# A change to a kernel

A Trainium2 kernel in Tile. Each change is traced through the code before it is run; then its result is given, and at the end why.

## The inputs

The reference program's inputs, by name, type and shape:

~~~text
L0_attn_x: float32 [4, 2048, 256]
L0_attn_weight_qkv: float32 [256, 768]
L0_attn_out_w: float32 [256, 256]
L0_attn_out_b: float32 [256]
L0_ffn_W_r: float32 [256, 256]
L0_ffn_W_k: float32 [256, 256]
L0_ffn_W_v: float32 [256, 256]
L0_ffn_mu_r: float32 [256]
L0_ffn_mu_k: float32 [256]
~~~

## The kernel

This version passes the check below.

~~~python
import concourse.bass as bass
import concourse.tile as tile
from concourse import mybir
from concourse.masks import make_identity
F32 = mybir.dt.float32
F32R = mybir.dt.float32r
F16 = mybir.dt.float16
I32 = mybir.dt.int32
AF = mybir.ActivationFunctionType
ALU = mybir.AluOpType
AX = mybir.AxisListType
B, N, D = 4, 2048, 256
P = 128
CH = 512
NCH = N // CH
QB = 256
NBLK = N // QB
NG = B * NBLK
KT = N // P
EPS = 1e-5
PSC = 32768.0
XA = 8
XB = 6
def build(tc, x, wqT, wkT, wvT, owT, out_b, w_rT, w_kT, w_vT, mu_r, mu_k, out):
    nc = tc.nc
    cp = tc.alloc_tile_pool(name="cp", bufs=1)
    pool = tc.alloc_tile_pool(name="mp", bufs=1)
    ps_s = tc.alloc_tile_pool(name="ps_s", bufs=2, space=bass.MemoryType.PSUM)
    ps_z = tc.alloc_tile_pool(name="ps_z", bufs=1, space=bass.MemoryType.PSUM)
    ps_m = tc.alloc_tile_pool(name="ps_m", bufs=2, space=bass.MemoryType.PSUM)
    def new(shape, dt, tag, name, bufs):
        return pool.tile(shape, dt, tag=tag, name=name, bufs=bufs)
    def new_m(name, shape=(P, 2, QB)):
        return ps_m.tile(list(shape), F32, tag="m", name=name)
    ident = cp.tile([P, P], F32, name="ident")
    nhalf = cp.tile([P, P], F32, name="nhalf")
    bias_bc = cp.tile([P, D], F32, name="bias_bc")
    mu_rs = cp.tile([P, 2], F32, name="mu_rs")
    mu_ks = cp.tile([P, 2], F32, name="mu_ks")
    GH = cp.tile([P, 2, D], F16, name="GH")
    GL = cp.tile([P, 2, D], F16, name="GL")
    esc = cp.tile([P, 1], F32, name="esc")
    nesc = cp.tile([P, 1], F32, name="nesc")
    ones = cp.tile([1, P], F32, name="ones")
    sm = cp.tile([P, 8], F32, name="sm")
    def pair_r(name):
        return cp.tile([P, 2, D], F32R, name=name + "H"), cp.tile([P, 2, D], F32R, name=name + "L")
    Wvo, Wr, Wk, Wv = (pair_r(n) for n in ("Wvo", "Wr", "Wk", "Wv"))
    def mm_group(out_ap, pairs):
        for i, (l, r) in enumerate(pairs):
            nc.tensor.matmul(out_ap, l, r, start=(i == 0), stop=(i == len(pairs) - 1))
    def three(a, b):
        return ((a[0], b[0]), (a[0], b[1]), (a[1], b[0]))
    X, XT, TT, PTs, DEN, Z, CARRY, AS, E = {}, {}, {}, {}, {}, {}, {}, {}, {}
    def rows(t, g, n):
        b, q = divmod(g, N // n)
        return t[b, q * n:(q + 1) * n, :].rearrange("(j p) d -> p j d", p=P)
    def stats(src, name):
        n = src.shape[1]
        st = new([P, n, 6], F32, f"st{n}", "st" + name, 2)
        mv = new([P, n, 2], F32, f"mv{n}", "mv" + name, 6)
        for j in range(n):
            nc.vector.bn_stats(st[:, j, :], src[:, j, :])
        for j in range(n):
            nc.vector.bn_aggr(mv[:, j, :], st[:, j, :])
        ve = new([P, 2, n], F32, f"ve{n}", "ve" + name, 6)
        nc.vector.tensor_scalar(ve[:, 0, :], mv[:, :, 1], EPS, None, ALU.add)
        nc.vector.tensor_scalar(ve[:, 1, :], mv[:, :, 0], -1.0, None, ALU.mult)
        rs = new([P, n], F32, f"rs{n}", "rs" + name, 6)
        nc.gpsimd.tensor_tensor(rs, ve[:, 0, :], nhalf[:, 0:n], ALU.pow)
        nm = new([P, n], F32, f"nm{n}", "nm" + name, 6)
        nc.gpsimd.tensor_tensor(nm, ve[:, 1, :], rs, ALU.mult)
        return nm, rs
    def eng(e):
        return {"dve": nc.vector, "pool": nc.gpsimd}[e]
    def norm(e, dst, src, nm, rs, j):
        if e == "act":
            nc.scalar.activation(dst, src, AF.Identity, bias=nm[:, j:j + 1], scale=rs[:, j:j + 1])
        else:
            eng(e).tensor_scalar(dst, src, rs[:, j:j + 1], nm[:, j:j + 1], ALU.mult, ALU.add)
    def half(T, g, tag):
        if g % 2 == 0:
            T[g // 2] = new([P, 4, 3, P], F16, tag, f"{tag}{g // 2}", 8)
        return T[g // 2][:, 2 * (g % 2):2 * (g % 2) + 2]
    def a_load(g):
        AS[g] = {"x": new([P, 2, D], F32, "xa", f"xa{g}", XA)}
        nc.sync.dma_start(out=AS[g]["x"], in_=rows(x, g, QB))
    def a_stats(g):
        AS[g]["st"] = stats(AS[g]["x"], f"a{g}")
    def a_norm(g, e1="pool", e2="pool"):
        S = AS[g]
        nm, rs = S["st"]
        S["X"] = half(X, g, "X")
        for j in range(2):
            norm(e1, S["X"][:, j, 0:2, :].rearrange("p a d -> p (a d)"), S["x"][:, j, :], nm, rs, j)
        for j in range(2):
            xh = S["x"][:, j, P:D]
            norm(e2, xh, xh, nm, rs, j)
    def a_split(g, e="dve"):
        Xh = AS[g]["X"]
        eng(e).tensor_tensor(Xh[:, :, 2, :], AS[g]["x"][:, :, P:D], Xh[:, :, 1, :], ALU.subtract)
    def a_tr(g):
        nc.sync.dma_start_transpose(out=half(XT, g, "XT").rearrange("p j a t -> p (j a) t"),
                                    in_=AS.pop(g)["X"].rearrange("p j a d -> p (j a d)"))
    def t_mm(g):
        js = slice(2 * (g % 2), 2 * (g % 2) + 2)
        xl, xhH, xhL = (XT[g // 2][:, js, a, :] for a in range(3))
        ps = new_m(f"tps{g}")
        for m in range(2):
            ms = slice(m * P, (m + 1) * P)
            mm_group(ps[:, m, :], [(GH[:, 0, ms], xl), (GL[:, 0, ms], xl), (GH[:, 1, ms], xhH),
                                   (GL[:, 1, ms], xhH), (GH[:, 1, ms], xhL)])
        TT[g] = ps
    def t_hi(g):
        tH = new([P, 2, QB], F16, "tH", f"tH{g}", 2)
        nc.scalar.copy(tH, TT[g])
        TT[g] = (TT[g], tH)
    def t_lo(g):
        ps, tH = TT[g]
        tL = new([P, 2, QB], F16, "tL", f"tL{g}", 2)
        nc.vector.tensor_tensor(tL, ps, tH, ALU.subtract)
        TT[g] = (tH, tL)
    def s_mm(g, i, h, s):
        tH, tL = TT[g]
        qs = slice(i * P, (i + 1) * P)
        for k in range(2):
            xl, xhH, xhL = (XT[(g // NBLK) * NCH + 2 * h + k][:, :, a, :] for a in range(3))
            mm_group(s[:, k, :], [(tH[:, 0, qs], xl), (tL[:, 0, qs], xl), (tH[:, 1, qs], xhH),
                                  (tL[:, 1, qs], xhH), (tH[:, 1, qs], xhL)])
    def pv(g, kts):
        if kts[0] == 0:
            Z[g] = ps_z.tile([P, 2, 512], F32, tag="z", name=f"z{g}")
        z, PT = Z[g], PTs[g]
        z0, z1 = z[:, 0, 0:QB], z[:, 1, 0:QB]
        for kt in kts:
            xl, xhH, xhL = (X[(g // NBLK) * NCH + kt // 4][:, kt % 4, a, :] for a in range(3))
            pH, pL = PT[:, kt // 8, kt % 8, :], PT[:, kt // 8, 8 + kt % 8, :]
            first, last = kt == 0, kt == KT - 1
            nc.tensor.matmul(z0, xl, pH, start=first, stop=False)
            nc.tensor.matmul(z0, xl, pL, start=False, stop=last)
            nc.tensor.matmul(z1, xhH, pH, start=first, stop=False)
            nc.tensor.matmul(z1, xhH, pL, start=False, stop=False)
            nc.tensor.matmul(z1, xhL, pH, start=False, stop=last)
    def hl_pair(name):
        return new([P, 2, QB], F32R, "H", "H" + name, 3), new([P, 2, QB], F32R, "L", "L" + name, 3)
    def tok_mm(ps, A, W):
        for j in range(2):
            ts = slice(j * P, (j + 1) * P)
            mm_group(ps[:, j, :], [(a[:, c, ts], w[:, c, :]) for c in range(2) for a, w in three(A, W)])
    class Block:
        def __init__(self, g):
            self.g = g
            self.q = g % NBLK
        def t(self, tag, bufs=2, dt=F32):
            return new([P, 2, QB], dt, tag, f"{tag}{self.g}_", bufs)
        def load(self):
            self.x = self.t("x", XB)
            nc.sync.dma_start(out=self.x, in_=rows(x, self.g, QB))
        def zout(self):
            z = Z[self.g][:, :, 0:QB]
            H, L = Z[self.g] = hl_pair(f"z{self.g}")
            nc.scalar.copy(H, z)
            nc.vector.tensor_tensor(L, z, H.bitcast(F32), ALU.subtract)
        def proj(self):
            self.ps = new_m(f"op{self.g}")
            tok_mm(self.ps, Z.pop(self.g), Wvo)
        def y_ln2(self):
            g = self.g
            dn = DEN[g]
            ds = new([P, 2], F32, "ds", f"ds{g}", 2)
            nc.vector.tensor_tensor(ds, dn[:, :, 0], dn[:, :, 1], ALU.add)
            nc.vector.tensor_scalar(ds, ds, PSC, None, ALU.mult)
            rd = new([P, 2], F32, "rd", f"rd{g}", 2)
            nc.vector.reciprocal(rd, ds)
            self.y = self.t("y")
            for j in range(2):
                nc.vector.scalar_tensor_tensor(self.y[:, j, :], self.ps[:, j, :], rd[:, j:j + 1], bias_bc,
                                               ALU.mult, ALU.add)
            self.st = stats(self.y, f"b{g}")
        def x1(self):
            nm, rs = self.st
            for j in range(2):
                norm("act", self.y[:, j, :], self.y[:, j, :], nm, rs, j)
            nc.gpsimd.tensor_tensor(self.x, self.x, self.y, ALU.add)
        def ln3(self):
            self.st = stats(self.x, f"c{self.g}")
        def h_norm(self):
            nm, rs = self.st
            self.h = self.t("h")
            for j in range(2):
                norm("act", self.h[:, j, :], self.x[:, j, :], nm, rs, j)
        def h_tr(self):
            self.ps = new_m(f"ht{self.g}")
            for c in range(2):
                for j in range(2):
                    nc.tensor.transpose(self.ps[:, c, j * P:(j + 1) * P], self.h[:, j, c * P:(c + 1) * P], ident)
        def h_out(self):
            g = self.g
            self.hT = hT = new([P, 2, QB + 1], F32, "hT", f"hT{g}", 2)
            if self.q == 0:
                nc.gpsimd.memset(hT[:, :, 0:1], 0.0)
            else:
                nc.gpsimd.tensor_copy(hT[:, :, 0:1], E[g - 1].hT[:, :, QB:QB + 1])
            nc.scalar.copy(hT[:, :, 1:QB + 1], self.ps)
            self.dd = self.t("dd", 1)
            nc.gpsimd.tensor_tensor(self.dd, hT[:, :, 1:QB + 1], hT[:, :, 0:QB], ALU.subtract)
        def mix(self, nm, mu):
            m = self.t("m" + nm, 1)
            for c in range(2):
                nc.vector.scalar_tensor_tensor(m[:, c, :], self.dd[:, c, :], mu[:, c:c + 1],
                                               self.hT[:, c, 0:QB], ALU.mult, ALU.add)
            return m
        def mixes(self):
            self.mk, self.mr = self.mix("k", mu_ks), self.mix("r", mu_rs)
        def split(self, nm, m):
            H, L = hl_pair(f"{nm}{self.g}")
            nc.scalar.copy(H, m)
            nc.gpsimd.tensor_tensor(L, m, H.bitcast(F32), ALU.subtract)
            return H, L
        def splits(self):
            self.k, self.r = self.split("k", self.mk), self.split("r", self.mr)
        def k_mm(self):
            self.ps = new_m(f"k{self.g}")
            for m in range(2):
                ms = slice(m * P, (m + 1) * P)
                mm_group(self.ps[:, m, :], [(w[:, c, ms], a[:, c, :]) for c in range(2) for w, a in three(Wk, self.k)])
        def k_act(self):
            self.ka = ka = self.t("ka", 1)
            self.kas = hl_pair(f"ka{self.g}")
            nc.scalar.activation(ka, self.ps, AF.Relu)
            nc.vector.scalar_tensor_tensor(ka, self.ps, 0.0, ka, ALU.max, ALU.mult)
            nc.scalar.copy(self.kas[0], ka)
        def k_lo(self):
            H, L = self.kas
            nc.vector.tensor_tensor(L, self.ka, H.bitcast(F32), ALU.subtract)
        def r_mm(self):
            self.ps = new_m(f"r{self.g}")
            tok_mm(self.ps, self.r, Wr)
        def r_act(self):
            self.th = self.t("th", 1)
            nc.scalar.activation(self.th, self.ps, AF.Tanh, scale=0.5)
        def o_mm(self):
            self.ps = new_m(f"o{self.g}")
            tok_mm(self.ps, self.kas, Wv)
        def y4(self):
            self.y = self.t("y4")
            nc.vector.scalar_tensor_tensor(self.y, self.th, 1.0, self.ps, ALU.add, ALU.mult)
        def ln4(self):
            self.st = stats(self.y, f"d{self.g}")
        def fin(self):
            nm, rs = self.st
            for j in range(2):
                norm("act", self.y[:, j, :], self.y[:, j, :], nm, rs, j)
            nc.gpsimd.tensor_tensor(self.x, self.x, self.y, ALU.add)
        def store(self):
            nc.sync.dma_start(out=rows(out, self.g, QB), in_=self.x)
    srcs = {"wq": wqT, "wk": wkT, "wv": wvT, "ow": owT, "w_k": w_kT, "w_r": w_rT, "w_v": w_vT}
    tags = {"wq": ("mk", 1), "wk": ("mr", 1), "wv": ("h", 2), "ow": ("y", 2), "w_k": ("ka", 1), "w_r": ("th", 1),
            "w_v": ("y4", 2), "w16": ("x", XB), "wvo": ("dd", 1)}
    W = {}
    def scratch(k):
        tag, bufs = tags[k]
        W[k] = new([P, 2, D], F32, tag, "scr_" + k, bufs)
    def w_load(eng_q, *ks):
        for k in ks:
            scratch(k)
            eng_q.dma_start(out=W[k], in_=srcs[k].rearrange("(c p) d -> p c d", p=P))
    def low(k, n, copy):
        w16 = W["w16"].rearrange("p c d -> p (c d)").bitcast(F16).rearrange("p (a c d) -> p a c d", a=4, c=2)[:, n]
        copy(w16, W[k][:, :, 0:P])
        copy(W[k][:, :, 0:P], w16)
    def outer(ps, a, b):
        for c in range(2):
            mm_group(ps[:, c, :], [(a[:, e, c * P:(c + 1) * P], b[:, e, :]) for e in range(2)])
    def split_w(src, pair):
        nc.scalar.copy(pair[0], src)
        nc.vector.tensor_tensor(pair[1], src, pair[0].bitcast(F32), ALU.subtract)
    def g_scale(gps):
        gm, gb, p2, rp = (sm[:, i:i + 1] for i in range(4))
        gmx = sm[0:1, 4:5]
        nc.vector.tensor_reduce(gm, gps, AX.XY, ALU.max, apply_absolute_value=True)
        mt = new_m("mt", (1, P))
        nc.tensor.transpose(mt, gm, ident)
        yield
        nc.vector.tensor_reduce(gmx, mt, AX.X, ALU.max)
        gbp = new_m("gbp", (P, 1))
        nc.tensor.matmul(gbp, ones, gmx, start=True, stop=True)
        yield
        nc.vector.tensor_scalar(gb, gbp, 2.0 ** -100, None, ALU.max)
        nc.vector.tensor_scalar(p2.bitcast(I32), gb.bitcast(I32), 0x7F800000, None, ALU.bitwise_and)
        nc.vector.reciprocal(rp, p2)
        nc.vector.tensor_scalar(rp, rp, 64.0, None, ALU.mult)
        nc.scalar.activation(GH, gps, AF.Copy, scale=rp)
        yield
        nc.vector.scalar_tensor_tensor(GL, gps, rp, GH, ALU.mult, ALU.subtract)
        nc.vector.tensor_scalar(esc, p2, 1.0 / 1024.0, None, ALU.mult)
        nc.vector.tensor_scalar(nesc, p2, -1.0 / 1024.0, None, ALU.mult)
        yield
    def head():
        nc.gpsimd.memset(nhalf, -0.5)
        nc.scalar.activation(ones, nhalf[0:1, :], AF.Copy, scale=-2.0)
        make_identity(nc, ident)
        scratch("w16")
        w_load(nc.sync, "wq")
        w_load(nc.scalar, "wk")
        for g in range(NBLK):
            a_load(g)
        low("wq", 0, nc.scalar.copy)
        low("wk", 1, nc.scalar.copy)
        gps = new_m("gps")
        outer(gps, W["wq"], W["wk"])
        gs = g_scale(gps)
        def n1(g):
            a_norm(g, "act", "pool" if g in POOLED else "dve")
        def n2(g):
            a_split(g, "pool" if g in POOLED else "dve")
            a_tr(g)
        POOLED = (2, 4, 6)
        a_stats(0)
        a_stats(1)
        n1(0)
        a_stats(2)
        n2(0)
        n1(1)
        next(gs)
        n2(1)
        a_stats(3)
        n1(2)
        n2(2)
        next(gs)
        a_stats(4)
        n1(3)
        next(gs)
        n2(3)
        a_stats(5)
        n1(4)
        next(gs)
        t_mm(0)
        n2(4)
        a_stats(6)
        n1(5)
        t_hi(0)
        n2(5)
        a_stats(7)
        t_lo(0)
        n1(6)
        n2(6)
        n1(7)
        n2(7)
        w_load(nc.sync, "wv", "ow", "w_k", "w_r", "w_v")
        nc.sync.dma_start(out=bias_bc, in_=out_b.partition_broadcast(P))
        nc.sync.dma_start(out=mu_ks, in_=mu_k.rearrange("(c p) -> p c", p=P))
        nc.sync.dma_start(out=mu_rs, in_=mu_r.rearrange("(c p) -> p c", p=P))
        low("wv", 2, nc.scalar.copy)
        a_load(NBLK)
    def rest_1():
        scratch("wvo")
        nc.scalar.copy(W["wvo"], W["vps"])
        split_w(W["wvo"], Wvo)
    def rest_2():
        split_w(W["w_k"], Wk)
        split_w(W["w_r"], Wr)
    def rest_3():
        nc.vector.tensor_scalar(W["w_v"], W["w_v"], 0.5, None, ALU.mult)
        split_w(W["w_v"], Wv)
    def hooks(it, i):
        e0, e1, e2, e3 = (E.get(it - d) for d in (2, 3, 4, 5))
        w1, pa, ms, w3, pb, end = [], [], [], [], [], []
        def on(e, lst, *names):
            if e is not None:
                lst += [getattr(e, n) for n in names]
        if i == 0:
            on(e0, w1, "zout")
            on(e3, w1, "y4")
            on(e1, w1, "h_norm")
            on(e0, pa, "proj")
            on(e1, pa, "h_tr")
            on(e1, ms, "h_out")
            on(e0, w3, "y_ln2")
            on(e3, w3, "ln4")
            on(e2, pb, "k_mm")
        else:
            on(e2, w1, "k_act")
            on(e0, w1, "x1")
            on(e3, w1, "fin")
            on(e2, pa, "r_mm")
            on(e2, ms, "r_act")
            on(e2, w3, "k_lo")
            on(e1, w3, "mixes")
            on(e0, w3, "ln3")
            on(e2, pb, "o_mm")
            on(e1, end, "splits")
            on(e3, end, "store")
            on(E.get(it - 1), end, "load")
            if 1 <= it < NG - 1:
                pa.insert(0, lambda: t_mm(it + 1))
                ms.insert(0, lambda: t_hi(it + 1))
                w3.insert(0, lambda: t_lo(it + 1))
        if it == 1:
            pb.append(rest_2 if i else rest_1)
        elif it == 2 and i == 0:
            pb.append(rest_3)
        b, q = divmod(it, NBLK)
        s = 2 * q + i
        for j in range(NBLK):
            g = (b + 1) * NBLK + j
            s0 = 2 * j if j < NBLK - 1 else 2 * j - 1
            for gg, s1 in ((g, s0), (g + NBLK, s0 + 2 * NBLK)):
                if NBLK <= gg < NG:
                    k = s - s1
                    if k == -1:
                        end.append(lambda g=gg: a_load(g))
                    elif k == 0:
                        w3.append(lambda g=gg: a_stats(g))
                    elif k == 1:
                        w1.append(lambda g=gg: a_norm(g))
                        w3.append(lambda g=gg: a_split(g))
                        end.append(lambda g=gg: a_tr(g))
        return w1, pa, ms, w3, pb, end
    def run(fs):
        for f in fs:
            f()
    class Scores:
        def __init__(self, g, i):
            self.g, self.i, self.n = g, i, f"{g}_{i}"
            if i == 0:
                E[g] = Block(g)
                PTs[g] = new([P, 2, KT, QB], F16, "PT", f"PT{g}", 2)
                DEN[g] = new([P, 2, 2], F32, "den", f"den{g}", 3)
            self.mx = new([P, 2], F32, "mx", f"mx{self.n}", 3)
            self.s, self.p, self.hl = [None] * 2, [None] * 2, [None] * 2
        def mm(self, h, pl=ps_s, tag="s"):
            self.s[h] = pl.tile([P, 2, 512], F32, tag=tag, name=f"s{self.n}_{h}")
            s_mm(self.g, self.i, h, self.s[h])
        def max(self, h):
            nc.vector.tensor_reduce(self.mx[:, h:h + 1], self.s[h], AX.XY, ALU.max)
        def bias(self):
            self.bb = new([P, 1], F32, "bb", f"bb{self.n}", 3)
            nc.vector.tensor_scalar(self.bb, self.mx[:, 0:1], self.mx[:, 1:2], nesc, ALU.max, ALU.mult)
        def exp(self, h):
            self.p[h] = new([P, 1024], F32, "p", f"p{self.n}_{h}", 3)
            nc.scalar.activation(self.p[h], self.s[h].rearrange("p a q -> p (a q)"), AF.Exp, bias=self.bb, scale=esc,
                                 accum_out=DEN[self.g][:, self.i, h:h + 1])
        def hi(self, h):
            self.hl[h] = new([P, 2, 1024], F16, "hl", f"hl{self.n}_{h}", 3)
            nc.scalar.activation(self.hl[h][:, 0, :], self.p[h], AF.Copy, scale=PSC)
        def lo(self, h):
            hl = self.hl[h]
            nc.vector.scalar_tensor_tensor(hl[:, 1, :], self.p[h], PSC, hl[:, 0, :], ALU.mult, ALU.subtract)
            nc.sync.dma_start_transpose(out=PTs[self.g][:, h, :, self.i * P:(self.i + 1) * P],
                                        in_=hl.rearrange("p a k -> p (a k)"))
    def first():
        s0, s1 = Scores(0, 0), Scores(0, 1)
        h0, h1 = hooks(0, 0), hooks(0, 1)
        s0.mm(0)
        s0.mm(1)
        t_mm(1)
        s1.mm(0, ps_z, "z")
        W["vps"] = new_m("vps")
        outer(W["vps"], W["wv"], W["ow"])
        s1.mm(1)
        s0.max(0)
        s0.max(1)
        s0.bias()
        s1.max(0)
        for h in range(2):
            s0.exp(h)
            s0.hi(h)
        t_hi(1)
        s0.lo(0)
        s1.max(1)
        s1.bias()
        s0.lo(1)
        t_lo(1)
        for h in range(2):
            s1.exp(h)
            s1.hi(h)
            s1.lo(h)
        for fs in h0 + h1:
            run(fs)
    def step(it, i):
        w1, pa, ms, w3, pb, end = hooks(it, i)
        run(w1)
        if it < NG:
            sc = Scores(it, i)
            for h in range(2):
                sc.mm(h)
                sc.max(h)
            sc.bias()
            for h in range(2):
                sc.exp(h)
        run(pa)
        if 1 <= it <= NG:
            pv(it - 1, range(8 * i, 8 * i + 8))
        run(ms)
        run(w3)
        run(pb)
        if it < NG:
            for h in range(2):
                sc.hi(h)
                sc.lo(h)
        run(end)
    with tc.manual_schedule():
        head()
        first()
        for it in range(1, NG + 6):
            for i in range(2):
                step(it, i)
    for pl in (ps_m, ps_z, ps_s, pool, cp):
        pl.release()
def kernel(**inputs):
    import numpy as np
    import concourse.bacc as _bacc
    from concourse.bass_utils import run_bass_kernel_spmd as _run
    a = {k[3:]: np.asarray(v) for k, v in inputs.items()}
    S = D // 4
    def roll(v, ax):
        return np.roll(v, S, axis=ax)
    def cc(v):
        return np.ascontiguousarray(v)
    wT = roll(a["attn_weight_qkv"].T, 1)
    arrays = {
        "x": cc(roll(a["attn_x"], 2)),
        "wqT": cc(wT[0:D]), "wkT": cc(wT[D:2 * D]), "wvT": cc(wT[2 * D:3 * D]),
        "owT": cc(roll(a["attn_out_w"].T, 1)),
        "out_b": cc(roll(a["attn_out_b"], 0)),
        "w_rT": cc(roll(roll(a["ffn_W_r"].T, 0), 1)),
        "w_kT": cc(roll(roll(a["ffn_W_k"].T, 0), 1)),
        "w_vT": cc(roll(roll(a["ffn_W_v"].T, 0), 1)),
        "mu_r": cc(roll(a["ffn_mu_r"], 0)),
        "mu_k": cc(roll(a["ffn_mu_k"], 0)),
    }
    nc = _bacc.Bacc("TRN2", target_bir_lowering=False, num_devices=1)
    ins = {}
    feed = {}
    for k, v in arrays.items():
        ins[k] = nc.dram_tensor(f"in_{k}_dram", v.shape, mybir.dt.from_np(v.dtype), kind="ExternalInput").ap()
        feed[f"in_{k}_dram"] = v
    out = nc.dram_tensor("out_0_dram", (B, N, D), F32, kind="ExternalOutput").ap()
    with tile.TileContext(nc) as tc:
        build(tc, out=out, **ins)
    r = _run(nc, [feed], core_ids=[0])
    return np.ascontiguousarray(np.roll(r.results[0]["out_0_dram"], -S, axis=2))
~~~

## The check

Each version is built for the chip and then run in the instruction-level simulator with its race detector on. The run must end, and the outputs must be finite and agree with the reference within bounds. A version can fail by a data race, a semaphore race, a deadlock, NaN or inf, wrong values, a read of memory that it has not written, or a refusal by the build. The simulator fills memory that was never written with NaN and refuses most reads of bytes that still belong to an earlier tile. Tile gives a tile its slot at its first write; tiles of one tag take their slots in the order in which the code first writes them, while other ready work may be reordered; a deadlock over slots is found when the kernel is built.

## Change 1, to the kernel above

~~~diff
--- before.py
+++ after.py
@@ -20,7 +20,7 @@
 EPS = 1e-5
 PSC = 32768.0
 XA = 8
-XB = 6
+XB = 7
 def build(tc, x, wqT, wkT, wvT, owT, out_b, w_rT, w_kT, w_vT, mu_r, mu_k, out):
     nc = tc.nc
     cp = tc.alloc_tile_pool(name="cp", bufs=1)
@@ -127,22 +127,20 @@
             xl, xhH, xhL = (XT[(g // NBLK) * NCH + 2 * h + k][:, :, a, :] for a in range(3))
             mm_group(s[:, k, :], [(tH[:, 0, qs], xl), (tL[:, 0, qs], xl), (tH[:, 1, qs], xhH),
                                   (tL[:, 1, qs], xhH), (tH[:, 1, qs], xhL)])
-    def pv(g, kts):
-        if kts[0] == 0:
+    def pv(g, kts, cs=(0, 1)):
+        if g not in Z:
             Z[g] = ps_z.tile([P, 2, 512], F32, tag="z", name=f"z{g}")
         z, PT = Z[g], PTs[g]
-        z0, z1 = z[:, 0, 0:QB], z[:, 1, 0:QB]
         for kt in kts:
             xl, xhH, xhL = (X[(g // NBLK) * NCH + kt // 4][:, kt % 4, a, :] for a in range(3))
             pH, pL = PT[:, kt // 8, kt % 8, :], PT[:, kt // 8, 8 + kt % 8, :]
-            first, last = kt == 0, kt == KT - 1
-            nc.tensor.matmul(z0, xl, pH, start=first, stop=False)
-            nc.tensor.matmul(z0, xl, pL, start=False, stop=last)
-            nc.tensor.matmul(z1, xhH, pH, start=first, stop=False)
-            nc.tensor.matmul(z1, xhH, pL, start=False, stop=False)
-            nc.tensor.matmul(z1, xhL, pH, start=False, stop=last)
+            for c in cs:
+                prs = ((xhH, pH), (xhH, pL), (xhL, pH)) if c else ((xl, pH), (xl, pL))
+                for n, (a, p) in enumerate(prs):
+                    nc.tensor.matmul(z[:, c, 0:QB], a, p, start=(kt == 0 and n == 0),
+                                     stop=(kt == KT - 1 and n == len(prs) - 1))
     def hl_pair(name):
-        return new([P, 2, QB], F32R, "H", "H" + name, 3), new([P, 2, QB], F32R, "L", "L" + name, 3)
+        return new([P, 2, QB], F32R, "H", "H" + name, 5), new([P, 2, QB], F32R, "L", "L" + name, 5)
     def tok_mm(ps, A, W):
         for j in range(2):
             ts = slice(j * P, (j + 1) * P)
@@ -156,14 +154,15 @@
         def load(self):
             self.x = self.t("x", XB)
             nc.sync.dma_start(out=self.x, in_=rows(x, self.g, QB))
-        def zout(self):
-            z = Z[self.g][:, :, 0:QB]
-            H, L = Z[self.g] = hl_pair(f"z{self.g}")
-            nc.scalar.copy(H, z)
-            nc.vector.tensor_tensor(L, z, H.bitcast(F32), ALU.subtract)
+        def zout(self, cs=slice(0, 2)):
+            if cs.start == 0:
+                self.z = hl_pair(f"z{self.g}")
+            (H, L), z = self.z, Z[self.g][:, cs, 0:QB]
+            nc.scalar.copy(H[:, cs, :], z)
+            nc.vector.tensor_tensor(L[:, cs, :], z, H[:, cs, :].bitcast(F32), ALU.subtract)
         def proj(self):
             self.ps = new_m(f"op{self.g}")
-            tok_mm(self.ps, Z.pop(self.g), Wvo)
+            tok_mm(self.ps, self.z, Wvo)
         def y_ln2(self):
             g = self.g
             dn = DEN[g]
@@ -177,24 +176,24 @@
                 nc.vector.scalar_tensor_tensor(self.y[:, j, :], self.ps[:, j, :], rd[:, j:j + 1], bias_bc,
                                                ALU.mult, ALU.add)
             self.st = stats(self.y, f"b{g}")
-        def x1(self):
+        def x1(self, ns=("act", "act"), e="pool"):
             nm, rs = self.st
             for j in range(2):
-                norm("act", self.y[:, j, :], self.y[:, j, :], nm, rs, j)
-            nc.gpsimd.tensor_tensor(self.x, self.x, self.y, ALU.add)
+                norm(ns[j], self.y[:, j, :], self.y[:, j, :], nm, rs, j)
+            eng(e).tensor_tensor(self.x, self.x, self.y, ALU.add)
         def ln3(self):
             self.st = stats(self.x, f"c{self.g}")
-        def h_norm(self):
+        def h_norm(self, ns=("act", "act")):
             nm, rs = self.st
             self.h = self.t("h")
             for j in range(2):
-                norm("act", self.h[:, j, :], self.x[:, j, :], nm, rs, j)
+                norm(ns[j], self.h[:, j, :], self.x[:, j, :], nm, rs, j)
         def h_tr(self):
             self.ps = new_m(f"ht{self.g}")
             for c in range(2):
                 for j in range(2):
                     nc.tensor.transpose(self.ps[:, c, j * P:(j + 1) * P], self.h[:, j, c * P:(c + 1) * P], ident)
-        def h_out(self):
+        def h_out(self, e="pool"):
             g = self.g
             self.hT = hT = new([P, 2, QB + 1], F32, "hT", f"hT{g}", 2)
             if self.q == 0:
@@ -203,19 +202,23 @@
                 nc.gpsimd.tensor_copy(hT[:, :, 0:1], E[g - 1].hT[:, :, QB:QB + 1])
             nc.scalar.copy(hT[:, :, 1:QB + 1], self.ps)
             self.dd = self.t("dd", 1)
-            nc.gpsimd.tensor_tensor(self.dd, hT[:, :, 1:QB + 1], hT[:, :, 0:QB], ALU.subtract)
+            eng(e).tensor_tensor(self.dd, hT[:, :, 1:QB + 1], hT[:, :, 0:QB], ALU.subtract)
         def mix(self, nm, mu):
             m = self.t("m" + nm, 1)
             for c in range(2):
                 nc.vector.scalar_tensor_tensor(m[:, c, :], self.dd[:, c, :], mu[:, c:c + 1],
                                                self.hT[:, c, 0:QB], ALU.mult, ALU.add)
             return m
+        def k_mix(self):
+            self.k = self.split("k", self.mix("k", mu_ks), "dve")
+        def r_mix(self):
+            self.r = self.split("r", self.mix("r", mu_rs), "pool")
         def mixes(self):
             self.mk, self.mr = self.mix("k", mu_ks), self.mix("r", mu_rs)
-        def split(self, nm, m):
+        def split(self, nm, m, e="pool"):
             H, L = hl_pair(f"{nm}{self.g}")
             nc.scalar.copy(H, m)
-            nc.gpsimd.tensor_tensor(L, m, H.bitcast(F32), ALU.subtract)
+            eng(e).tensor_tensor(L, m, H.bitcast(F32), ALU.subtract)
             return H, L
         def splits(self):
             self.k, self.r = self.split("k", self.mk), self.split("r", self.mr)
@@ -247,11 +250,8 @@
             nc.vector.scalar_tensor_tensor(self.y, self.th, 1.0, self.ps, ALU.add, ALU.mult)
         def ln4(self):
             self.st = stats(self.y, f"d{self.g}")
-        def fin(self):
-            nm, rs = self.st
-            for j in range(2):
-                norm("act", self.y[:, j, :], self.y[:, j, :], nm, rs, j)
-            nc.gpsimd.tensor_tensor(self.x, self.x, self.y, ALU.add)
+        def fin(self, **kw):
+            self.x1(**kw)
         def store(self):
             nc.sync.dma_start(out=rows(out, self.g, QB), in_=self.x)
     srcs = {"wq": wqT, "wk": wkT, "wv": wvT, "ow": owT, "w_k": w_kT, "w_r": w_rT, "w_v": w_vT}
@@ -391,7 +391,7 @@
             on(e2, pb, "o_mm")
             on(e1, end, "splits")
             on(e3, end, "store")
-            on(E.get(it - 1), end, "load")
+            on(E.get(it), end, "load")
             if 1 <= it < NG - 1:
                 pa.insert(0, lambda: t_mm(it + 1))
                 ms.insert(0, lambda: t_hi(it + 1))
@@ -405,7 +405,7 @@
         for j in range(NBLK):
             g = (b + 1) * NBLK + j
             s0 = 2 * j if j < NBLK - 1 else 2 * j - 1
-            for gg, s1 in ((g, s0), (g + NBLK, s0 + 2 * NBLK)):
+            for gg, s1 in ((g, s0 + (g == NBLK)), (g + NBLK, s0 + 2 * NBLK)):
                 if NBLK <= gg < NG:
                     k = s - s1
                     if k == -1:
@@ -480,6 +480,7 @@
             run(fs)
     def step(it, i):
         w1, pa, ms, w3, pb, end = hooks(it, i)
+        last = (it, i) == (NG - 1, 1)
         run(w1)
         if it < NG:
             sc = Scores(it, i)
@@ -489,23 +490,103 @@
             sc.bias()
             for h in range(2):
                 sc.exp(h)
+                if last:
+                    sc.hi(h)
+                    sc.lo(h)
         run(pa)
         if 1 <= it <= NG:
             pv(it - 1, range(8 * i, 8 * i + 8))
         run(ms)
         run(w3)
         run(pb)
-        if it < NG:
+        if not last:
             for h in range(2):
                 sc.hi(h)
                 sc.lo(h)
         run(end)
+    def tail():
+        e27, e28, e29, e30, e31 = (E[g] for g in range(NG - 5, NG))
+        mid, lo, hi = ("dve", "act"), slice(0, 1), slice(1, 2)
+        g = NG - 1
+        e30.zout()
+        e30.proj()
+        e30.y_ln2()
+        e29.h_norm()
+        e29.h_tr()
+        e29.h_out()
+        e28.k_mm()
+        e28.k_act()
+        e28.r_mm()
+        e28.r_act()
+        e28.k_lo()
+        e27.y4()
+        e30.x1(e="dve")
+        e30.ln3()
+        e27.ln4()
+        pv(g, range(KT), (0,))
+        e29.mixes()
+        e29.splits()
+        e28.o_mm()
+        e27.fin()
+        e27.store()
+        e31.zout(lo)
+        e30.h_norm(mid)
+        e30.h_tr()
+        pv(g, range(KT), (1,))
+        e28.y4()
+        e30.h_out("dve")
+        e28.ln4()
+        e30.k_mix()
+        e30.r_mix()
+        e28.fin()
+        e28.store()
+        e31.zout(hi)
+        e31.proj()
+        e31.y_ln2()
+        e29.k_mm()
+        e29.k_act()
+        e29.r_mm()
+        e29.r_act()
+        e31.x1(mid, "dve")
+        e31.ln3()
+        e29.k_lo()
+        e29.o_mm()
+        e30.k_mm()
+        e31.h_norm(mid)
+        e31.h_tr()
+        e30.k_act()
+        e31.h_out("dve")
+        e31.k_mix()
+        e30.r_mm()
+        e30.r_act()
+        e30.k_lo()
+        e31.r_mix()
+        e31.k_mm()
+        e30.o_mm()
+        e29.y4()
+        e31.k_act()
+        e31.k_lo()
+        e29.ln4()
+        e31.r_mm()
+        e31.r_act()
+        e31.o_mm()
+        e30.y4()
+        e29.fin()
+        e29.store()
+        e30.ln4()
+        e31.y4()
+        e31.ln4()
+        e30.fin(ns=mid)
+        e30.store()
+        e31.fin(ns=mid, e="dve")
+        e31.store()
     with tc.manual_schedule():
         head()
         first()
-        for it in range(1, NG + 6):
+        for it in range(1, NG):
             for i in range(2):
                 step(it, i)
+        tail()
     for pl in (ps_m, ps_z, ps_s, pool, cp):
         pl.release()
 def kernel(**inputs):
~~~

### Trace

1. Hunks, in order.
 - `XB = 7`: tag x gains one slot.
 - `pv`: takes `cs`, and creates z on `g not in Z`.
 - `hl_pair`: tags H and L go from 3 to 5 slots.
 - `zout`/`proj`: the pair moves to `self.z`, with optional halves.
 - `x1`, `h_norm`, `h_out`, `split`: engine arguments; `k_mix`, `r_mix` are new; `fin` calls `x1`.
 - `hooks`: x is loaded for `E.get(it)`; g=8's slot is shifted by one.
 - `step`: the last step does `hi`/`lo` early.
 - `tail` replaces iterations 32 to 37.

2. Space. Growth is 2048 (x) + 4096 (H) + 4096 (L) = 10240 bytes.
 - cp: ident 512, nhalf 512, bias_bc 1024, GH and GL 2048, ones 512, eight weights 16384, five small ones at 32 = 160. Sum 21152.
 - mp: x 14336, xa 16384, X and XT 49152, tH and tL 4096, H and L 20480, PT 32768, p 12288, hl 12288, y and h 8192, hT 2×2080 = 4160, dd/mk/mr/ka/th 10240, y4 4096, statistics 128+768, den/mx/bb 288, ds/rd 128. Sum 189792.
 - Total 210944. The Trainium skill's SBUF page gives 224 − 16, about 208 KiB. It fits with about 1,900 bytes spare. PSUM is unchanged: 4 + 2 + 2 banks.

3. `pv` arithmetic. For kt=0, c=0 issues (xl,pH) with start, then (xl,pL); c=1 issues three with start only at n=0. At kt=15 stop falls on n=1 or n=2. This is the old sequence. For g=30, kts 0..7 creates z30 and 8..15 finds it in Z. `zout` no longer overwrites `Z[g]`, and `proj` reads `self.z`, which `zout` sets because `slice(0, 2).start == 0`.

4. Could the split z for g=31 clear or collide? z is [P,2,512] fp32, so c=0 and c=1 are separate 2 KiB banks. `e31.zout(lo)` reads bank 0 after all c=0 matmuls, while the second `pv` writes bank 1. The PSUM page confines `first_mm` to the output's own bank. `zout(hi)` uses the existing H, L and follows the c=1 matmuls. Both halves are written before `proj`.

5. Loads of x. `hooks(0,1)` runs after `Scores(0,0)` made E[0], so `E.get(0)` exists; it=31 loads E[31]. Each block loads once. At step (it,1) `store` of it−5 comes before `load` of it. Live blocks are at most six, plus w16 early; w16's last use is `low("wv", 2, ...)` in head, so block 6 finds a slot.

6. Shift for g=8. s1 becomes 1, so at s=0, k=−1 appends `a_load(8)`, though head still ends in `a_load(NBLK)`. Is the double load a fault? `AS[8]` is replaced by a second xa tile. The first has only its DMA write, after which it can be released; slots of xa0 and following were released by `a_split`. `h0` runs its load before `h1` runs `a_stats(8)`, and `a_norm(8)` comes at s=2, before `a_norm(9)` at s=3, so `half` has X[4]. XT[4] is ready long before `t_mm(8)` at it=7. Wasteful, not wrong.

7. Last step. At (31,1) `exp(0)`, `hi(0)`, `lo(0)`, `exp(1)`, ... produce PT31 once; `if not last` skips the second pass. Every remaining `it` is below NG, so `sc` exists.

8. Stage coverage at the start of the tail: (31,0) and (31,1) have finished E26; E27 through `o_mm`; E28 through `splits`; E29 through `ln3`; `pv(30)` complete. The tail continues: E27 y4/ln4/fin/store, E28 from `k_mm`, E29 from `h_norm`, E30 from `zout`, E31 from `pv`. Each block's stages are in order, and `self.ps` is consumed before it is reassigned: `e30.h_out` precedes `e30.k_mm`, and `r_act` precedes `o_mm`.

9. th has one slot, and `e28.r_act` comes before `e27.y4`, which reads th27. Deadlock? ACT holds th28's write until `e27.y4` on DVE. DVE's earlier entries are the subtraction of `e30.zout()`, `y_ln2`, the k_act product and `k_lo`; the ACT results these need (zout, Relu, kas copy) precede `r_act`. `y4` also needs o27, already issued. DVE gets through and releases th27.

10. Same pattern at `e30.r_act` before `e29.y4`. PSUM tag m holds o29 and r30, so `e31.k_mm` waits. DVE before `e29.y4`: `e31.k_mix` (its H copy is before r_act on ACT), `e30.k_lo`, and the product of `e31.r_mix`. None needs k31 or ACT work behind r_act; r_mix's H copy feeds only Pool and PE. `e29.y4` frees o29 and th29. Third case: `e31.r_act` before `e30.y4`, with o30 and r31 held and `e31.o_mm` waiting. DVE before it: k_act31, `e31.k_lo`, `e29.ln4`; all free of th31 and o31. No cycle.

11. Other m waits: at `e31.h_tr`, o29 and k30 are held. k30 is released by `e30.k_act`, on ACT and DVE after `e31.h_norm`, neither needing ht31. During `e29.h_tr`, o27 holds one slot and the other rotates through op30, ht29, k28, r28, each consumed before the DVE or ACT entry that blocks. That relies on slots coming from a free pool, as Tile's allocator does.

12. H and L: live at the peak are k29, r29, z31, k30, r30: five, exactly the slots. `proj(31)` then frees z31, and `e29.k_mm` frees k29 before ka29 is written. Later at most three or four are live.

13. One-slot tags. dd29 is used by `mixes` before `e30.h_out`; dd30 by `r_mix` before `e31.h_out`. ka29 is read by `e29.k_lo` before `e30.k_act`; ka30 by `e30.k_lo` before `e31.k_act`. hT31 needs a slot freed by hT29, whose last read is `e30.h_out`'s column copy. y4: `e28.fin` precedes `e29.y4`, and `e29.fin` precedes `e31.y4`. At most a handful of the six statistics slots are live.

14. Operands: DVE `tensor_scalar` with two [P,1] fp32 scalars, and DVE adds and subtracts on SBUF, all start at partition 0. Pool receives no PSUM operand.

15. Weighing: no fault was found. The riskiest new access is th28's write before th27's last read; `e27.y4()` on DVE, independent of that write, closes it. Residual risks are the margin of about 1,900 bytes and the builder's treatment of these waits. A pass is forecast.

Verdict before the run: it passes the check (chance of passing: 85 in 100).

### Result

The version passed the check.

## Why change 1 passed

A near version deadlocked:

~~~text
DeadlockException: Deadlock detected!
Tile Hk30_11001 (needed by I-11003, InstTensorCopy from kernel.py::220) is waiting for a slot of tag 'H' of pool 'mp' (bufs=3); all of that tag's slots are held by Hk29_10893, Hr29_10897, Hz31_10918.
If the tiles on a line above must be live at the same time, raise bufs= for their tag or give some of them another tag.
  line 621, in kernel: with tile.TileContext(nc) as tc:
~~~

From that version to this one:

~~~diff
--- before.py
+++ after.py
@@ -141,5 +141,5 @@
                                      stop=(kt == KT - 1 and n == len(prs) - 1))
     def hl_pair(name):
-        return new([P, 2, QB], F32R, "H", "H" + name, 3), new([P, 2, QB], F32R, "L", "L" + name, 3)
+        return new([P, 2, QB], F32R, "H", "H" + name, 5), new([P, 2, QB], F32R, "L", "L" + name, 5)
     def tok_mm(ps, A, W):
         for j in range(2):
@@ -572,9 +572,9 @@
         e31.o_mm()
         e30.y4()
+        e29.fin()
+        e29.store()
         e30.ln4()
         e31.y4()
         e31.ln4()
-        e29.fin()
-        e29.store()
         e30.fin(ns=mid)
         e30.store()
~~~

The near version broke on the slots of tag H. Before `e30.k_mix()` writes Hk30, the tiles Hk29 and Hr29 from `e29.splits()` and Hz31 from `e31.zout(lo)` are all unread by their matmuls. `e30.r_mix()` then adds Hr30, so five tiles are live, and `hl_pair` in this version gives five slots.

With 3 slots the near version's message names exactly those holders: Hk29, Hr29 and Hz31, with Hk30 waiting. The code shows why none could leave. Hk30's first write is `nc.scalar.copy(H, m)` on the scalar queue. `e31.zout(hi)`, which completes Hz31, puts its copy later on that queue, so `e31.proj()` cannot run. `e29.k_mm()` and `e29.r_mm()`, which would free Hk29 and Hr29, stand behind `proj` on the tensor queue.

With five slots both copies proceed, `proj` frees Hz31, and `e29.k_mm()` frees Hk29 before `e29.k_act()` needs a slot for ka29. The diff's other hunk concerns tag y4, which the message does not name. Tag y4 has two slots, so block 31's y4 tile waits for block 29's; in the near version the Pool add of `e29.fin()` stood behind the Pool work of `e31.ln4()`, which needs `e31.y4()`. With `e29.fin()` moved up, that cycle is gone too; no run shown tests it alone. The deciding rule, that a tile waits at its first write until a slot of its tag is released, comes from the check's text and the message. The order on each queue comes from the code.

On a chip. No chip run of this version is shown, and a pass in the simulator leaves that open.

The trace in hindsight. Step 12 decided it: it lists k29, r29, z31, k30 and r30 against five slots, and the recount agrees, as does its release by `e31.proj()` and `e29.k_mm()`. One clause is false: step 11 counts r28 among the tiles consumed before the entry that blocks, yet its reader `e28.r_act()` is that entry, waiting for th27. This does no harm, since `e27.y4()` frees th27 without needing r28 or the next tile of tag m, o28. Step 13's order of `e29.fin()` before `e31.y4()` is what the diff's second hunk supplies. The totals 21152, 189792 and 210944 bytes recount, leaving about 1,900 bytes. Step 15 gave its attention to th28, while the near version's run shows that tag H was where that version stopped; step 12 had already closed it. Step 11 also relies on slots coming from a free pool, which is how Tile allocates them. The pass settles the doubts left open in step 15, the space margin and the builder's treatment of the waits, for the build and the simulator only.

To carry over. When a hand-ordered tail interleaves stages of several blocks, list for each tag the tiles written but not yet read for the last time at each new first write, and check that the reads that free a slot do not stand, on an in-order queue, behind work that needs the waiting write or anything queued after it.
